# A change to a kernel

A Trainium2 kernel in raw Bass. Each change is traced through the code before it is run; then its result is given, and at the end why.

## The inputs

From the reference program:

~~~python
kernel_name = 'mk_lm_tower_d1_tok_ids768_r4_c4c8c2'
~~~

The reference program's inputs, by name, type and shape:

~~~text
x: int32 [4, 512]
L0_tok_weight: float32 [50257, 192]
L0_attn_qkv_weight: float32 [576, 192]
L0_attn_qkv_bias: float32 [576]
L0_attn_proj_weight: float32 [192, 192]
L0_attn_proj_bias: float32 [192]
L0_ffn_in_weight: float32 [768, 192]
L0_ffn_in_bias: float32 [768]
L0_ffn_out_weight: float32 [768, 192]
~~~

## The kernel

This version passes the check below. Parts that the changes do not touch are left out, as marked.

~~~python
from contextlib import ExitStack
import concourse.bass as bass
from concourse import mybir
F32 = mybir.dt.float32
F32R = mybir.dt.float32r
BF16 = mybir.dt.bfloat16
I32 = mybir.dt.int32
U32 = mybir.dt.uint32
ALU = mybir.AluOpType
ACT = mybir.ActivationFunctionType
AX = mybir.AxisListType
P = 128
HEADS = 12
ALPHA = 0.35
EPS = 1e-5
FOUR_THIRDS_DOWN = 1.3333332538604736
EXPONENT_BITS = 0x7F800000
HPU = 4
TILE_COLS = 32
PARTS = 3
PRODUCTS = 7
Q_PART = (0, 0, 0, 1, 1, 1, 2)
K_PART = (0, 1, 2, 0, 1, 2, 0)
Q_RUNS = ((0, 3, 0, 0), (3, 3, 1, 0), (6, 1, 2, 0))
K_RUNS = ((0, 3, 0, 1), (3, 3, 0, 1), (6, 1, 0, 0))
LEAD = 7
def decoder_layer(nc, x, emb, qkv_w, qkv_b, proj_w, proj_b, ffn_w1, ffn_b1, ffn_w2, out):
    BATCH, SEQ = x.shape
    C = emb.shape[1]
    F = ffn_w1.shape[0]
    HD = C // HEADS
    SCALE = float(HD) ** -0.5
    CH = C // 2
    CB = C - P
    WIDE = P + 2 * CB
    TT = SEQ // P
    NT = BATCH * TT
    GROUPS = HEADS // HPU
    STACK = PRODUCTS * HD
    ROWS = STACK + PARTS
    KT = TT
    FT = F // P
    UNIT_CH = HPU * HD
    UNITS = BATCH * GROUPS
    BLOCKS = (((0, 0), (0, 1)), ((1, 0), (1, 1)), ((0, 2), (1, 2)))
    QKT = len(BLOCKS)
    qk_parts = nc.dram_tensor("qk_parts", [BATCH, QKT, PARTS, P, SEQ], BF16, kind="Internal").ap()
    out_t = out.rearrange("b (p t) c -> b p t c", p=P)
    with ExitStack() as ctx:
        def sb(name, shape, dt=F32):
            return ctx.enter_context(nc.sbuf_tensor(name, shape, dt))
        def sem(name):
            return ctx.enter_context(nc.semaphore(name))
        ps = ctx.enter_context(nc.psum_tensor("ps", [P, 8, 512], F32))
# ... lines 55 to 66 left out
        prob = sb("prob", [P, KT, HPU, SEQ])
        def borrow(kt, at, *shape):
            room = prob[:, kt:kt + 2, :, :].rearrange("p k h n -> p (k h n)")
            return room[:, at:at + shape[0] * shape[1]].rearrange("p (a b) -> p a b", a=shape[0])
# ... lines 71 to 82 left out
        X = [[sb(f"X{i}_{n}", [P, SEQ], F32R) for n in ("hi", "lo", "both")] for i in range(2)]
# ... lines 84 to 86 left out
        qk_scale = sb("qk_scale", [P, QKT])
        xT = sb("xT", [P, 2, BATCH * SEQ])
        attn = xT[:, :, :].rearrange("p a (b c) -> p (a b) c", c=UNIT_CH)[:, 0:UNITS * TT, :].rearrange(
            "p (u t) c -> p u t c", u=UNITS)
        xmax_b = sb("xmax_b", [P, 2, BATCH])
        xmax = sb("xmax", [P, 2])
# ... lines 93 to 100 left out
        inv = sb("inv", [P, 2])
        parts = sb("parts", [P, 2, QKT, PARTS, SEQ], BF16)
        room = parts[:, :, :, :, :].rearrange("p a b c n -> p (a b c n)").bitcast(F32)
        a_cur = room[:, 0:TT * WIDE].rearrange("p (t c) -> p t c", t=TT)
        hid32 = room[:, TT * WIDE:TT * WIDE + 2 * SEQ].rearrange("p (m n) -> p m n", m=2)
        v_all = sb("v_all", [P, BATCH, KT, C])
        QS = [sb(f"QS{g}", [ROWS, HPU, SEQ], BF16) for g in range(GROUPS)]
        KS = [sb(f"KS{g}", [ROWS, HPU, SEQ], BF16) for g in range(GROUPS)]
        VU = [sb(f"VU{g}", [P, KT, HPU, TILE_COLS]) for g in range(GROUPS)]
        ones = sb("ones", [PARTS, SEQ], BF16)
        negmax = sb("negmax", [P, TT, HPU])
        negrest = sb("negrest", [P, TT, HPU])
        mparts = sb("mparts", [P, TT, PARTS, HPU], BF16)
        mrows = sb("mrows", [PARTS * HPU, SEQ], BF16)
        o_sb = z[:, 1, 0:2, :].rearrange("p t c -> p (t c)")
        rden = sb("rden", [P, TT, HPU])
        hid = [sb(f"hid_{n}", [P, FT, SEQ], F32R) for n in ("hi", "lo")]
        newton = sb("newton", [P, 3, NT])
        ids_in = sem("ids_in")
        gathered = [sem(f"gathered{b}") for b in range(BATCH)]
        wq_in, wp_in, w1_in, small_in, w2_in = (sem(n) for n in ("wq_in", "wp_in", "w1_in", "small_in", "w2_in"))
        consts = sem("consts")
        stats_done, aggr_done, rstd_steps, z_done = (sem(n) for n in ("stats_done", "aggr_done", "rstd_steps", "z_done"))
        root_done, wv_in = sem("root_done"), sem("wv_in")
# ... lines 125 to 128 left out
        odd_hi = sem("odd_hi")
        ones_in, far_scaled = sem("ones_in"), sem("far_scaled")
        xmax_steps, xmax_ready, wmax_ready = (sem(n) for n in ("xmax_steps", "xmax_ready", "wmax_ready"))
        xpow_ready, wpow_ready, cs_steps, w_scaled = (sem(n) for n in ("xpow_ready", "wpow_ready", "cs_steps", "w_scaled"))
# ... lines 133 to 139 left out
        vu_ready = sem("vu_ready")
        a_mm, a_read = sem("a_mm"), sem("a_read")
        m_parts, m_turned, m_taken = (sem(n) for n in ("m_parts", "m_turned", "m_taken"))
        b_mm, p_ready = sem("b_mm"), sem("p_ready")
        pv_done = sem("pv_done")
        o_taken, o_turned, rden_ready, attn_ready = (sem(n) for n in ("o_taken", "o_turned", "rden_ready", "attn_ready"))
        a_copied, a_turned, aT_hi, aT_lo, proj_mm, h1_ready = (sem(n) for n in ("a_copied", "a_turned", "aT_hi", "aT_lo", "proj_mm", "h1_ready"))
        stats2, aggr2, eps2, rstd2, z2_done, z_turned, zT_hi, zT_lo = (sem(n) for n in ("stats2", "aggr2", "eps2", "rstd2", "z2_done", "z_turned", "zT_hi", "zT_lo"))
        f1_mm, gelu_done, hid_hi, hid_lo, f2_mm, y_ready, y_out = (sem(n) for n in ("f1_mm", "gelu_done", "hid_hi", "hid_lo", "f2_mm", "y_ready", "y_out"))
        def nat(tile, rows, j, c):
            return tile[0:rows, j, c * P:(c + 1) * P]
# ... lines 151 to 157 left out
        JOB_COLS = 3 * P
        def job_views(n):
            _, _, _, dst, c, col = weight_jobs[n]
            bank = ps[:, 4 + n % 4, 0:JOB_COLS]
            if c is None:
                return (bank.rearrange("p (c n) -> p c n", c=2), *(d[:, :, col:col + C] for d in dst))
            return (bank, *(d[:, c, col:col + JOB_COLS] for d in dst))
        WJ = len(weight_jobs)
        WEIGHTS_AFTER = ((), (4, 5), (6, 7), ())
        QKV_JOBS = 3
        def raw_weights(n):
            room = v_all[:, :, :, :].rearrange("p b t c -> p (b t c)")
            end = BATCH * KT * C - (WJ - 1 - n) * JOB_COLS
            tile = room[:, end - JOB_COLS:end]
            return tile.rearrange("p (c n) -> p c n", c=2) if weight_jobs[n][4] is None else tile
        FILLED = 5 + 2 * QKT + 2 * GROUPS
        LAST = KT * UNITS - 1
        PAIRS = HPU // 2
        Q_DMAS = 16 * (len(Q_RUNS) + len(K_RUNS))
        M_DMAS = 16 * PARTS
        EARLY = ((0,) * (QKT + TT), (0,) * (QKT + TT), (0, 0, 0, 0, 0, 1, 1), (3, 3, 3, 2, 2, 2, 2))
        UNIT_BANKS = HPU * TT
        def max_bank(j, early):
            return j % 2 if early else (0, 1, 7)[(j + (j >= 2)) % 3]
        def wait_apart(engine, semaphore, value):
            engine.wait_ge(semaphore, value)
            engine.sem_inc(passed, 1)
        passed = sem("passed")
        block = ctx.enter_context(nc.Block())
        @block.sync
        def _(sp):
            sp.dma_start(ids[:, :].rearrange("p (b t) -> p b t", t=TT), x.rearrange("b (p t) -> p b t", t=TT)).then_inc(ids_in, 16)
            for tile, halves in enumerate(BLOCKS):
# ... lines 191 to 197 left out
            for tile, halves in enumerate(BLOCKS):
                for half, (side, g) in enumerate(halves):
                    row = side * C + g * UNIT_CH
                    sp.dma_start(qkb[half * UNIT_CH:(half + 1) * UNIT_CH, tile:tile + 1],
                                 qkv_b[row:row + UNIT_CH].rearrange("(h d o) -> d h o", d=HD, o=1),
                                 allow_slow_non_contiguous=True).then_inc(small_in, 16)
            sp.dma_start(vbias[:, :], qkv_b[2 * C:3 * C].rearrange("(a c) -> a c", a=1).broadcast_to([P, C])).then_inc(small_in, 16)
            sp.dma_start(pbias[:, :], proj_b.rearrange("(a c) -> a c", a=1).broadcast_to([P, C])).then_inc(small_in, 16)
            sp.dma_start(b1[:, :], ffn_b1.rearrange("(j p) -> p j", p=P), allow_slow_non_contiguous=True).then_inc(small_in, 16)
            sp.dma_start(w2[:, :, :], ffn_w2.rearrange("(j p) c -> p j c", p=P)).then_inc(w2_in, 16)
            sp.wait_ge(filled, 5)
            for g in range(GROUPS):
                sp.dma_start(KS[g][STACK:ROWS, :, :], ones[:, :].unsqueeze(1).broadcast_to([PARTS, HPU, SEQ])).then_inc(ones_in, 16)
            def store_parts(b, tiles=range(QKT)):
                for tile in tiles:
                    sp.wait_ge(lo_done, QKT * b + tile + 1)
                    sp.dma_start(qk_parts[b, tile].rearrange("n r s -> r n s"), parts[:, b % 2, tile, :, :]).then_inc(stored[b % 2][tile], 16)
            def load_unit(b, g):
                for to, side, (n, count, first, step) in [(QS[g], 0, run) for run in Q_RUNS] + [(KS[g], 1, run) for run in K_RUNS]:
                    tile, half = next((i, j) for i in range(QKT) for j in range(2) if BLOCKS[i][j] == (side, g))
                    rows = slice(half * UNIT_CH, (half + 1) * UNIT_CH)
                    last = first + (count if step else 1)
                    piece = qk_parts[bass.ds(b, 1), tile, first:last, rows, :].rearrange(
                        "o n (d h) s -> (o n) d (h s)", d=HD).broadcast_to([count, HD, HPU * SEQ])
                    sp.dma_start(to[n * HD:(n + count) * HD, :, :].rearrange("r h s -> r (h s)"), piece).then_inc(qk_in[g], 16)
# ... lines 223 to 240 left out
            with sp.Fori(0, BATCH) as b:
                sp.wait_ge(y_ready, 2 + 2 * b + 2)
                sp.dma_start(out_t[bass.ds(b, 1), :, :, :].rearrange("o p t c -> p (o t) c"),
                             h[:, bass.ds(TT * b, TT), :]).then_inc(y_out, 16)
            sp.wait_ge(y_out, 16 * BATCH)
        @block.gpsimd
        def _(gp):
            gp.wait_ge(ids_in, 16)
            def gather(b):
                for t in range(b * TT, (b + 1) * TT):
                    gp.indirect_dma_start(
                        out=h[:, t, :], out_offset=None, in_=emb[:, :],
                        in_offset=bass.IndirectOffsetOnAxis(ap=ids[:, t:t + 1], axis=0),
                    ).then_inc(gathered[b], 16)
            gather(0)
# ... lines 256 to 264 left out
            for n in range(QKV_JOBS, WJ):
                _, hi, lo = job_views(n)
                gp.wait_ge(w_raw_done, n + 1 - QKV_JOBS)
                gp.wait_ge(w_hi_done, n + 1)
                gp.tensor_tensor(lo, raw_weights(n), hi.bitcast(F32), ALU.subtract).then_inc(w_lo_pool, 1)
            gp.wait_ge(wmax_ready, 1)
            gp.wait_ge(filled, 4)
            gp.tensor_tensor(wpow[:, :], wmax[:, :], powers[:, 1, :], ALU.pow).then_inc(wpow_ready, 1)
            gp.wait_ge(xmax_ready, 1)
            gp.tensor_tensor(xpow[:, :], xmax[:, :], powers[:, 0, :], ALU.pow).then_inc(xpow_ready, 1)
            for n in range(QKT * BATCH):
                b, tile = n // QKT, n % QKT
                gp.wait_ge(mid_done, n + 1)
                gp.tensor_tensor(parts[:, b % 2, tile, 2, :], rest[:, tile, :], parts[:, b % 2, tile, 1, :], ALU.subtract).then_inc(lo_done, 1)
            def copy_v(b, g):
                chs = slice(g * UNIT_CH, (g + 1) * UNIT_CH)
                gp.tensor_tensor(
                    VU[g][:, :, :, 0:HD],
                    v_all[:, bass.ds(b, 1), :, chs].rearrange("p o t (h c) -> p (o t) h c", c=HD),
                    vbias[:, chs].rearrange("p (h c) -> p h c", c=HD).unsqueeze(1).broadcast_to([P, KT, HPU, HD]),
                    ALU.add).then_inc(vu_ready, 1)
            gp.wait_ge(v_taken, TT * BATCH)
            gp.wait_ge(filled, FILLED)
            for g in range(GROUPS):
                copy_v(0, g)
            gp.wait_ge(z_done, NT)
            gp.tensor_tensor(h[:, :, :], h[:, :, :], pbias[:, :].unsqueeze(1).broadcast_to([P, NT, C]),
                             ALU.add).then_inc(bias_added, 1)
            gp.wait_ge(w2_in, 16)
            gp.tensor_copy(w2s[0][:, :, :], w2[:, :, :]).then_inc(w2_hi_done, 1)
            gp.wait_ge(w2_hi_done, 1)
            gp.tensor_tensor(w2s[1][:, :, :], w2[:, :, :], w2s[0][:, :, :].bitcast(F32), ALU.subtract).then_inc(w2_lo_done, 1)
            with gp.Fori(1, BATCH) as b:
                for g in range(GROUPS):
                    gp.wait_ge(pv_done, KT + KT * (GROUPS * (b - 1) + g + 1))
                    copy_v(b, g)
            def rstd_of(b):
                wait_apart(gp, aggr2, TT * b + TT)
                gp.tensor_scalar(rstd[:, 0:TT], mv[:, 0:TT, 1], EPS, None, ALU.add).then_inc(eps2, 1)
                gp.wait_ge(eps2, b + 1)
                gp.tensor_tensor(rstd[:, 0:TT], rstd[:, 0:TT], minus_half[:, 0:TT], ALU.pow).then_inc(rstd2, 1)
            def copy_attn(b):
                gp.wait_ge(attn_ready, 1 + GROUPS * (b + 1))
                if not (isinstance(b, int) and b == 0):
                    gp.wait_ge(a_turned, 2 * b)
                rows = attn[:, bass.ds(GROUPS * b, GROUPS), :, :].rearrange("p g t c -> p t g c")
                gp.tensor_copy(a_cur[:, :, 0:P].rearrange("p t (g c) -> p t g c", g=2),
                               rows[:, :, 0:2, :]).then_inc(a_copied, 1)
                gp.tensor_copy(a_cur[:, :, P:WIDE].rearrange("p t (g c) -> p t g c", g=2),
                               rows[:, :, 2:3, :].broadcast_to([P, TT, 2, CB])).then_inc(a_copied, 1)
            def twice(b):
                wait_apart(gp, z2_done, TT * (b + 1))
                gp.tensor_copy(z[:, 0, :, C:WIDE], z[:, 0, :, P:C]).then_inc(z2_twice, 1)
# ... lines 318 to 328 left out
        def _(act):
            def roots(b):
                here = slice(b * TT, (b + 1) * TT)
                act.wait_ge(aggr_done, TT * (b + 1))
                act.activation(root[:, here], mv[:, here, 1], ACT.Sqrt, bias=eps[:, 0:1]).then_inc(root_done, 1)
            def high_weights(jobs):
                for n in jobs:
                    bank, hi, _ = job_views(n)
                    act.wait_ge(w_turned, n + 1)
                    if n >= QKV_JOBS:
                        act.activation(raw_weights(n), bank, ACT.Copy).then_inc(w_raw_done, 1)
                    act.activation(hi, bank, ACT.Copy).then_inc(w_hi_done, 1)
            def twice(b):
                act.wait_ge(z_done, TT * (b + 1))
                act.activation(z[:, b % 2, :, C:WIDE], z[:, b % 2, :, P:C], ACT.Copy).then_inc(z_twice, 1)
# ... lines 344 to 350 left out
            for b in range(BATCH):
# ... lines 352 to 354 left out
                for k in (2 * b, 2 * b + 1):
                    act.wait_ge(turned, k + 1)
                    act.activation(xT[:, k % 2, b * SEQ:(b + 1) * SEQ], ps[:, k % 4, :], ACT.Copy).then_inc(untied, 1)
                high_weights(WEIGHTS_AFTER[b])
            act.wait_ge(qkb_ready, 1)
            act.wait_ge(filled, 5 + 2 * QKT)
            def smooth_hi(b):
                if b >= 2:
                    act.wait_ge(v_mm, TT * (b - 1))
                for c, to in ((0, X[b % 2][0]), (1, X[b % 2][2])):
                    act.activation(to[:, :], xT[:, c, b * SEQ:(b + 1) * SEQ], ACT.Copy,
                                   scale=inv[:, c:c + 1]).then_inc(x_hi_done, 1)
            def max_rows(b, g, first=False):
                act.wait_ge(m_turned, GROUPS * b + g + 1)
                if not first:
                    before = (b, g - 1) if g else (b - 1, GROUPS - 1)
                    act.wait_ge(m_in[before[1]], M_DMAS * (before[0] + 1))
                act.activation(mrows[:, :], ps[0:PARTS * HPU, 7, :].bitcast(BF16)[:, 0:SEQ],
                               ACT.Copy).then_inc(m_taken, 1)
                act.wait_ge(m_taken, GROUPS * b + g + 1)
                for n in range(PARTS):
                    act.dma_start(QS[g][STACK + n:STACK + n + 1, :, :], mrows[n * HPU:(n + 1) * HPU, :]).then_inc(m_in[g], 16)
            def qkv_out(b, first=False):
                for tile in range(QKT):
                    act.wait_ge(qk_mm, QKT * b + tile + 1)
                    if not first:
                        act.wait_ge(lo_done, QKT * (b - 1) + tile + 1)
                    if b >= 2:
# ... lines 383 to 394 left out
            for b in range(BATCH):
                if b + 1 < BATCH:
                    smooth_hi(b + 1)
                qkv_out(b, first=b == 0)
            max_rows(0, 0, first=True)
            def exps(step, kt):
                for pair in range(PAIRS):
                    act.wait_ge(b_mm, PAIRS * step + pair + 1)
                    if pair == 0:
                        act.wait_ge(pv_done, step + 1)
                    act.activation(prob[:, kt, 2 * pair:2 * pair + 2, :],
                                   ps[:, 2 + 2 * pair:4 + 2 * pair, :], ACT.Exp).then_inc(p_ready, 1)
            def out_copy(unit):
                act.wait_ge(pv_done, KT + KT * (unit + 1))
                act.wait_ge(o_turned, 1 + unit)
                act.activation(o_sb[:, :], ps[:, 6, :], ACT.Copy).then_inc(o_taken, 1)
            exps(0, 0)
            def unit_exps(b, g, last=False):
                unit = GROUPS * b + g
                exps(KT * unit + 1, 1)
                exps(KT * unit + 2, 2)
                if not last:
                    nb, ng = (b, g + 1) if g + 1 < GROUPS else (b + 1, 0)
                    max_rows(nb, ng)
                exps(KT * unit + 3, 3)
                if not last:
                    exps(KT * unit + 4, 0)
                out_copy(unit)
# ... lines 423 to 427 left out
            def high(b, buffer, bank, ready, done):
                for c, to in ((0, buffer[0]), (1, buffer[2])):
                    act.wait_ge(ready, 2 * b + c + 1)
                    act.activation(to[:, :], ps[:, bank + c, :], ACT.Copy).then_inc(done, 1)
            def gelus(b):
                act.wait_ge(y_ready, 2 + 2 * b)
                for m in range(FT):
                    act.wait_ge(f1_mm, FT * b + m + 1)
                    if m % 2:
                        act.activation(hid[0][:, m, :], ps[:, 4 + m % 2, :], ACT.Gelu, bias=b1[:, m:m + 1]).then_inc(odd_hi, 1)
                    act.wait_ge(hid_lo, FT * b + m + 1)
                    act.activation(hid32[:, m % 2, :], ps[:, 4 + m % 2, :], ACT.Gelu, bias=b1[:, m:m + 1]).then_inc(gelu_done, 1)
# ... lines 440 to 447 left out
        def _(dve):
# ... lines 449 to 451 left out
            dve.memset(powers[:, 1, :], ALPHA - 1.0).then_inc(filled, 1)
            dve.memset(ones[:, :], 1.0).then_inc(filled, 1)
            for tile, halves in enumerate(BLOCKS):
                for half, (side, _) in enumerate(halves):
                    dve.memset(qk_scale[half * UNIT_CH:(half + 1) * UNIT_CH, tile:tile + 1],
                               1.0 if side else SCALE).then_inc(filled, 1)
            for g in range(GROUPS):
                dve.memset(VU[g][:, :, :, HD:TILE_COLS], 0.0).then_inc(filled, 1)
# ... lines 460 to 462 left out
            def normal(to, rows, t, done):
                dve.tensor_scalar(to[:, 0:C], rows, mv[:, t, 0:1], rstd[:, t:t + 1], ALU.subtract, ALU.mult).then_inc(done, 1)
            def low_weights(n):
                bank, hi, lo = job_views(n)
                dve.wait_ge(w_hi_done, n + 1)
                if n < 2:
                    dve.tensor_reduce(wmax_p[:, 0, n:n + 1], bank, AX.X, ALU.max,
                                      apply_absolute_value=True).then_inc(wmax_steps, 1)
                if n == 2:
                    dve.tensor_reduce(wmax_p[:, 1, :], bank, AX.X, ALU.max,
                                      apply_absolute_value=True).then_inc(wmax_steps, 1)
                dve.tensor_tensor(lo, bank, hi.bitcast(F32), ALU.subtract).then_inc(w_lo_done, 1)
            def largest(b):
                dve.wait_ge(untied, 2 * (b + 1))
                dve.tensor_reduce(xmax_b[:, :, b], xT[:, :, b * SEQ:(b + 1) * SEQ], AX.X, ALU.max,
                                  apply_absolute_value=True).then_inc(xmax_steps, 1)
            for b in range(BATCH):
                here = range(b * TT, (b + 1) * TT)
# ... lines 481 to 503 left out
                if b == 0:
                    for n in range(QKV_JOBS):
                        low_weights(n)
                    dve.wait_ge(wmax_steps, QKV_JOBS)
                    dve.tensor_tensor(wmax[:, :], wmax_p[:, 0, :], wmax_p[:, 1, :], ALU.max).then_inc(wmax_ready, 1)
                    dve.wait_ge(small_in, 16 * 9)
                    dve.tensor_tensor(qkb_s[:, :], qkb[:, :], qk_scale[:, :], ALU.mult).then_inc(qkb_ready, 1)
                else:
                    largest(b - 1)
            largest(BATCH - 1)
            dve.wait_ge(xmax_steps, BATCH)
            dve.tensor_reduce(xmax[:, :], xmax_b[:, :, :], AX.X, ALU.max).then_inc(xmax_ready, 1)
            dve.wait_ge(wpow_ready, 1)
            dve.wait_ge(xpow_ready, 1)
            dve.tensor_tensor(raw[:, :], xpow[:, :], wpow[:, :], ALU.mult).then_inc(cs_steps, 1)
            dve.wait_ge(cs_steps, 1)
            dve.tensor_scalar(raw43[:, :], raw[:, :], FOUR_THIRDS_DOWN, None, ALU.mult).then_inc(cs_steps, 1)
            dve.wait_ge(cs_steps, 2)
            dve.tensor_scalar(cs[:, :].bitcast(U32), raw43[:, :].bitcast(U32), EXPONENT_BITS, None,
                              ALU.bitwise_and).then_inc(cs_steps, 1)
            dve.wait_ge(cs_steps, 3)
            dve.reciprocal(inv[:, :], cs[:, :]).then_inc(cs_steps, 2)
            dve.wait_ge(cs_steps, 5)
            def row_maximum(n, head, t, early=False):
                dve.wait_ge(a_mm, n + 1)
                dve.tensor_reduce(negmax[:, t, head:head + 1], ps[:, max_bank(TT * head + t, early), :], AX.X, ALU.max,
                                  negate=True).then_inc(a_read, 1)
            def split_maximum(unit):
                dve.wait_ge(a_read, HPU * TT * (unit + 1))
                if not (isinstance(unit, int) and unit == 0):
                    dve.wait_ge(m_turned, unit)
                dve.tensor_copy(mparts[:, :, 0, :], negmax[:, :, :]).then_inc(m_parts, 1)
                dve.wait_ge(m_parts, 4 * unit + 1)
                dve.tensor_tensor(negrest[:, :, :], negmax[:, :, :], mparts[:, :, 0, :], ALU.subtract).then_inc(m_parts, 1)
                dve.wait_ge(m_parts, 4 * unit + 2)
                dve.tensor_copy(mparts[:, :, 1, :], negrest[:, :, :]).then_inc(m_parts, 1)
                dve.wait_ge(m_parts, 4 * unit + 3)
                dve.tensor_tensor(mparts[:, :, 2, :], negrest[:, :, :], mparts[:, :, 1, :], ALU.subtract).then_inc(m_parts, 1)
            def smooth_lo(b):
                hi, lo, both = X[b % 2]
                tokens = slice(b * SEQ, (b + 1) * SEQ)
                dve.wait_ge(x_hi_done, 2 * b + 1)
                dve.scalar_tensor_tensor(lo[:, :], xT[:, 0, tokens], inv[:, 0:1], hi[:, :].bitcast(F32),
                                         ALU.mult, ALU.subtract).then_inc(x_lo_done, 1)
                dve.wait_ge(x_hi_done, 2 * b + 2)
                dve.scalar_tensor_tensor(both[CB:P, :], xT[CB:P, 1, tokens], inv[CB:P, 1:2],
                                         both[CB:P, :].bitcast(F32), ALU.mult, ALU.subtract).then_inc(x_lo_done, 1)
            for part in qkvT:
                dve.tensor_scalar(part[:, 0, :], part[:, 0, :].bitcast(F32), cs[:, 0:1], None, ALU.mult).then_inc(w_scaled, 1)
            smooth_lo(0)
            def split(b, tile):
                n = QKT * b + tile + 1
                dve.wait_ge(qk_taken, n)
                dve.wait_ge(hi_done, n)
                dve.tensor_tensor(rest[:, tile, :], qk32[:, tile, :], parts[:, b % 2, tile, 0, :], ALU.subtract).then_inc(rest_done, 1)
                dve.wait_ge(rest_done, n)
                dve.tensor_copy(parts[:, b % 2, tile, 1, :], rest[:, tile, :]).then_inc(mid_done, 1)
            def chunk_maximum(chunk):
                for t in range(TT):
                    row_maximum(TT * chunk + t, chunk % HPU, t, early=True)
            def early_maxima(n, count):
                for i in range(n, n + count):
                    row_maximum(i, i // TT % HPU, i % TT, early=True)
                    if i == HPU * TT - 1:
                        split_maximum(0)
                return n + count
            early = 0
            for b in range(BATCH):
                if b + 1 < BATCH:
                    smooth_lo(b + 1)
                for tile in range(QKT):
                    split(b, tile)
                    early = early_maxima(early, EARLY[b][tile])
                early = early_maxima(early, sum(EARLY[b][QKT:]))
            early_maxima(early, LEAD * TT - early)
            def normalise(unit):
                o = ps[:, 7, :].rearrange("p (t h c) -> p t h c", t=TT, h=HPU)
                dve.wait_ge(o_turned, 1 + unit + 1)
                dve.reciprocal(rden[:, :, :], o[:, :, :, HD:HD + 1].rearrange("p t h o -> p t (h o)")).then_inc(rden_ready, 1)
                dve.wait_ge(rden_ready, unit + 1)
                dve.tensor_tensor(
                    attn[:, bass.ds(unit, 1), :, :].rearrange("p o t (h d) -> p (o t) h d", d=HD), o[:, :, :, 0:HD],
                    rden[:, :, :].unsqueeze(3).broadcast_to([P, TT, HPU, HD]), ALU.mult).then_inc(attn_ready, 1)
            chunk_maximum(LEAD)
            split_maximum(1)
            with dve.Fori(0, UNITS - 2) as unit:
                for n in range(HPU * TT):
                    row_maximum(HPU * TT * (unit + 2) + n, n // TT, n % TT)
                split_maximum(unit + 2)
                normalise(unit)
            def high(b, buffer, bank, ready, done):
                for c, to in ((0, buffer[0]), (1, buffer[2])):
                    dve.wait_ge(ready, 2 * b + c + 1)
                    dve.tensor_copy(to[:, :], ps[:, bank + c, :]).then_inc(done, 1)
            def low(b, buffer, bank, hi_done, done):
                hi, lo, both = buffer
                dve.wait_ge(hi_done, 2 * b + 1)
                dve.tensor_tensor(lo[:, :], ps[:, bank, :], hi[:, :].bitcast(F32), ALU.subtract).then_inc(done, 1)
                dve.wait_ge(hi_done, 2 * b + 2)
                dve.tensor_tensor(both[CB:P, :], ps[CB:P, bank + 1, :], both[CB:P, :].bitcast(F32),
                                  ALU.subtract).then_inc(done, 1)
            def residual(b, bank):
                for i in range(2):
                    rows = h[:, bass.ds(TT * b + 2 * i, 2), :]
                    dve.wait_ge(proj_mm, 2 * b + i + 1)
                    dve.tensor_tensor(rows, ps[:, bank + i, :].rearrange("p (t c) -> p t c", t=2)[:, :, 0:C], rows,
                                      ALU.add).then_inc(h1_ready, 1)
                wait_apart(dve, h1_ready, 2 * b + 2)
                for t in range(TT):
                    dve.bn_stats(stats[:, t, :], h[:, bass.ds(TT * b + t, 1), :].rearrange("p o c -> p (o c)")).then_inc(stats2, 1)
                wait_apart(dve, stats2, TT * b + TT)
                for t in range(TT):
                    dve.bn_aggr(mv[:, t, :], stats[:, t, :]).then_inc(aggr2, 1)
            def second_norm(b):
                dve.wait_ge(rstd2, b + 1)
                for t in range(TT):
                    normal(z[:, 0, t, :], h[:, bass.ds(TT * b + t, 1), :].rearrange("p o c -> p (o c)"), t, z2_done)
            def split_hidden(b, tiles):
                for m in tiles:
                    dve.wait_ge(gelu_done, FT * b + m + 1)
                    if m % 2:
                        dve.wait_ge(odd_hi, FT // 2 * b + m // 2 + 1)
                    else:
                        dve.tensor_copy(hid[0][:, m, :], hid32[:, m % 2, :]).then_inc(hid_hi, 1)
                        dve.wait_ge(hid_hi, FT // 2 * b + m // 2 + 1)
                    dve.tensor_tensor(hid[1][:, m, :], hid32[:, m % 2, :], hid[0][:, m, :].bitcast(F32),
                                      ALU.subtract).then_inc(hid_lo, 1)
            def result(b, i):
                rows = h[:, bass.ds(TT * b + 2 * i, 2), :]
                dve.wait_ge(f2_mm, 2 * b + i + 1)
                dve.tensor_tensor(rows, ps[:, 6 + i, :].rearrange("p (t c) -> p t c", t=2)[:, :, 0:C], rows,
                                  ALU.add).then_inc(y_ready, 1)
# ... lines 636 to 666 left out
        def _(pe):
            mm = pe.matmul
            pe.nop().then_inc(pv_done, KT)
            pe.nop().then_inc(o_turned, 1)
            pe.nop().then_inc(attn_ready, 1)
            pe.nop().then_inc(y_ready, 2)
            pe.nop().then_inc(hid_lo, 2)
            pe.wait_ge(consts, 4)
            def turn_weights(jobs):
                for n in jobs:
                    pe.wait_ge(doubled, (1, 1, 2, 3, 4, 4, 4, 4)[n])
                    if 4 <= n < 4 + QKV_JOBS:
                        pe.wait_ge(w_lo_done, n - 3)
                    if n >= 4 + QKV_JOBS:
                        pe.wait_ge(w_hi_done, n - 3)
                    for src, col in weight_jobs[n][2]:
                        rows = src.shape[0]
                        last = pe.transpose(ps[:, 4 + n % 4, col:col + rows], src, ident[0:rows, 0:rows])
                    last.then_inc(w_turned, 1)
            turn_weights(range(4))
            for b in range(BATCH):
                for c in range(2):
                    k = 2 * b + c
                    if c == 0:
                        pe.wait_ge(z_done, TT * (b + 1))
                    else:
                        pe.wait_ge(z_twice, b + 1)
                    if k >= 4:
                        pe.wait_ge(untied, k - 3)
                    for t in range(TT):
                        last = pe.transpose(ps[:, k % 4, t * P:(t + 1) * P],
                                            z[:, b % 2, t, c * P:(c + 1) * P], ident[:, :])
                    last.then_inc(turned, 1)
                turn_weights(WEIGHTS_AFTER[b])
            def scores_for_max(b, g, head, chunk, tiles, early=False, first=False):
                if head == 0 and 0 in tiles:
                    pe.wait_ge(qk_in[g], Q_DMAS * (b + 1))
                for t in tiles:
                    j = TT * head + t
                    if early or j < 4:
                        if not (first and t < 2):
                            pe.wait_ge(a_read, TT * chunk + t - 1)
                    elif j == 4:
                        pe.wait_ge(m_taken, GROUPS * b + g)
                    else:
                        pe.wait_ge(a_read, TT * chunk + t - 2)
                    mm(ps[:, max_bank(j, early), :], QS[g][0:STACK, head, t * P:(t + 1) * P], KS[g][0:STACK, head, :],
                       start=True, stop=True).then_inc(a_mm, 1)
            def turn_max(unit):
                pe.wait_ge(m_parts, 4 * unit + 4)
                pe.wait_ge(attn_ready, 1 if isinstance(unit, int) and unit == 0 else unit)
                for t in range(TT):
                    last = pe.transpose(ps[0:PARTS * HPU, 7, :].bitcast(BF16)[:, t * P:(t + 1) * P],
                                        mparts[:, t, :, :].rearrange("p a h -> p (a h)"), ident16[:, :])
                last.then_inc(m_turned, 1)
            def scores(b, g, kt, step, pairs=range(PAIRS), first=False):
                if kt == 0 and 0 in pairs:
                    pe.wait_ge(m_in[g], M_DMAS * (b + 1))
                for pair in pairs:
                    if not first:
                        pe.wait_ge(p_ready, PAIRS * (step - 1) + pair + 1)
                    for head in (2 * pair, 2 * pair + 1):
                        last = mm(ps[:, 2 + head, :], KS[g][:, head, kt * P:(kt + 1) * P], QS[g][:, head, :],
                                  start=True, stop=True)
                    last.then_inc(b_mm, 1)
            def weigh(unit, g, kt, first=False):
                pe.wait_ge(p_ready, PAIRS * (KT * unit + kt + 1))
                if kt == 0:
                    pe.wait_ge(vu_ready, unit + 1)
                    pe.wait_ge(o_taken, unit)
                for head in range(HPU):
                    last = mm(ps[head * TILE_COLS:(head + 1) * TILE_COLS, 6, :], VU[g][:, kt, head, :],
                              prob[:, kt, head, :], start=kt == 0, stop=kt == KT - 1)
                last.then_inc(pv_done, 1)
            def turn_out(unit):
                pe.wait_ge(o_taken, unit + 1)
                if isinstance(unit, int) and unit == UNITS - 2:
                    pe.wait_ge(m_taken, UNITS)
                elif isinstance(unit, int) and unit == UNITS - 1:
                    pe.wait_ge(attn_ready, UNITS)
                else:
                    pe.wait_ge(a_read, UNIT_BANKS * (unit + 3) - 2)
                for t in range(TT):
                    last = pe.transpose(ps[:, 7, t * P:(t + 1) * P], o_sb[:, t * P:(t + 1) * P], ident[:, :])
                last.then_inc(o_turned, 1)
            def at(b, g, steps):
                return b + (g + steps) // GROUPS, (g + steps) % GROUPS
            def chunk(b, g, ahead, tiles=range(TT), first=False):
                nb, ng = at(b, g, ahead // HPU)
                if isinstance(nb, int) and nb >= BATCH:
                    return
                early = isinstance(b, int) and HPU * (GROUPS * b + g) + ahead <= LEAD
                scores_for_max(nb, ng, ahead % HPU, HPU * (GROUPS * b + g) + ahead, tiles, early, first)
            def step(b, g, kt):
                unit = GROUPS * b + g
                nb, ng = at(b, g, (kt + 1) // KT)
                more = not (isinstance(nb, int) and nb == BATCH)
                if more:
                    scores(nb, ng, (kt + 1) % KT, KT * unit + kt + 1)
                chunk(b, g, LEAD + kt, (0, 1))
                weigh(unit, g, kt)
                if kt == 1 and not (isinstance(b, int) and unit == UNITS - 1):
                    turn_max(unit + 1)
                chunk(b, g, LEAD + kt, (2, 3))
            def turn(rows, bank, done):
                for c in range(2):
                    for t in range(TT):
                        last = pe.transpose(ps[:, bank + c, t * P:(t + 1) * P], rows[:, t, c * P:(c + 1) * P], ident[:, :])
                    last.then_inc(done, 1)
            def turn_attn(b, bank):
                pe.wait_ge(a_copied, 2 * b + 2)
                if bank:
                    pe.wait_ge(h1_ready, 2 * b)
                turn(a_cur, bank, a_turned)
            def turn_z(b):
                pe.wait_ge(z2_twice, b + 1)
                turn(z[:, 0, :, :], 0, z_turned)
            def project(b, bank):
                pe.wait_ge(aT_lo, 2 * b + 2)
                for t in range(TT):
                    for i, (w, c, n) in enumerate(WX):
                        last = mm(ps[:, bank + t // 2, (t % 2) * 256:(t % 2) * 256 + C],
                                  X[0][n][:, t * P:(t + 1) * P], projT[w][:, c, :], start=i == 0, stop=i == 4)
                    if t % 2:
                        last.then_inc(proj_mm, 1)
            def ffn1(b):
                pe.wait_ge(zT_lo, 2 * b + 2)
                for m in range(FT):
                    if m >= 2:
                        pe.wait_ge(gelu_done, FT * b + m - 1)
                    for i, (w, c, n) in enumerate(WX):
                        last = mm(ps[:, 4 + m % 2, :], w1T[w][:, c, m * P:(m + 1) * P], X[1][n][:, :],
                                  start=i == 0, stop=i == 4)
                    last.then_inc(f1_mm, 1)
            def ffn2(b, half):
                pe.wait_ge(hid_lo, 2 + FT * (b + 1))
                pe.wait_ge(y_ready, 2 * b + half + 1)
                pe.wait_ge(attn_ready, 1 + UNITS)
                for t in (2 * half, 2 * half + 1):
                    for w, n in ((0, 0), (0, 1), (1, 0)):
                        for m in range(FT):
                            last = mm(ps[:, 6 + half, (t % 2) * 256:(t % 2) * 256 + C],
                                      hid[n][:, m, t * P:(t + 1) * P], w2s[w][:, m, :],
                                      start=m + n + w == 0, stop=m == FT - 1 and w == 1)
                last.then_inc(f2_mm, 1)
            def between(step):
                if step == LAST - 6:
                    pe.wait_ge(a_read, TT * HPU * UNITS)
                    turn_attn(0, 0)
                if step == LAST - 5:
# ... lines 817 to 837 left out
            WX = ((0, 0, 0), (0, 0, 1), (1, 0, 0), (0, 1, 2), (1, 1, 2))
# ... lines 839 to 841 left out
            def early_banks(n, count):
                for i in range(n, n + count):
                    chunk(0, 0, i // TT, (i % TT,), first=i < TT)
                return n + count
            early, due = 0, 0
            for b in range(BATCH):
                for tile in range(QKT):
# ... lines 849 to 851 left out
                    for i, (w, c, n) in enumerate(WX):
# ... lines 853 to 862 left out
                        last = mm(ps[:, 2 + tile, :], qkvT[w][:, c, cols], X[b % 2][n][:, :],
                                  start=i == 0, stop=i == 4)
                    last.then_inc(qk_mm, 1)
                    early, due = early_banks(early, due), EARLY[b][tile]
                for t in range(TT):
# ... lines 868 to 872 left out
                    for i, (w, c, x_part) in enumerate(WX):
                        last = mm(ps[:, 5 + t % 3, 0:C], X[b % 2][x_part][:, tok], qkvT[w][:, c, 2 * C:3 * C],
                                  start=i == 0, stop=i == 4)
                    last.then_inc(v_mm, 1)
                    early, due = early_banks(early, due), EARLY[b][QKT + t]
            pe.wait_ge(v_taken, TT * (BATCH - 1) + 3)
# ... lines 879 to 881 left out
            pe.wait_ge(v_taken, TT * BATCH)
            pe.wait_ge(ones_in, 16 * GROUPS)
            scores(0, 0, 0, 0, first=True)
            step(0, 0, 0)
# ... lines 886 to 905 left out
_INS = ['x', 'L0_tok_weight', 'L0_attn_qkv_weight', 'L0_attn_qkv_bias', 'L0_attn_proj_weight', 'L0_attn_proj_bias',
        'L0_ffn_in_weight', 'L0_ffn_in_bias', 'L0_ffn_out_weight']
def kernel(**inputs):
# ... lines 909 to 914 left out
    for name in _INS:
        a = _np.ascontiguousarray(inputs[name])
        arrays[f"in_{name}_dram"] = a
        args.append(nc.dram_tensor(f"in_{name}_dram", a.shape, _mybir.dt.from_np(a.dtype), kind="ExternalInput").ap())
    shape = (*inputs['x'].shape, inputs['L0_tok_weight'].shape[1])
    args.append(nc.dram_tensor("out_0_dram", shape, _mybir.dt.float32, kind="ExternalOutput").ap())
# ... lines 921 to 924 left out
~~~

## The check

Each version is built for the chip and then run in the instruction-level simulator with its race detector on. The run must end, and the outputs must be finite and agree with the reference within bounds. A version can fail by a data race, a semaphore race, a deadlock, NaN or inf, wrong values, a read of memory that it has not written, or a refusal by the build. The simulator fills memory that was never written with NaN and refuses most reads of bytes that still belong to an earlier tile.

## Change 1, to the kernel above

~~~diff
--- before.py
+++ after.py
@@ -107,11 +107,11 @@
         QS = [sb(f"QS{g}", [ROWS, HPU, SEQ], BF16) for g in range(GROUPS)]
         KS = [sb(f"KS{g}", [ROWS, HPU, SEQ], BF16) for g in range(GROUPS)]
         VU = [sb(f"VU{g}", [P, KT, HPU, TILE_COLS]) for g in range(GROUPS)]
-        ones = sb("ones", [PARTS, SEQ], BF16)
-        negmax = sb("negmax", [P, TT, HPU])
+        negmax = sb("negmax", [P, UNITS, TT, HPU])
         negrest = sb("negrest", [P, TT, HPU])
         mparts = sb("mparts", [P, TT, PARTS, HPU], BF16)
         mrows = sb("mrows", [PARTS * HPU, SEQ], BF16)
+        ones = mrows[0:PARTS, :]
         o_sb = z[:, 1, 0:2, :].rearrange("p t c -> p (t c)")
         rden = sb("rden", [P, TT, HPU])
         hid = [sb(f"hid_{n}", [P, FT, SEQ], F32R) for n in ("hi", "lo")]
@@ -177,8 +177,11 @@
         M_DMAS = 16 * PARTS
         EARLY = ((0,) * (QKT + TT), (0,) * (QKT + TT), (0, 0, 0, 0, 0, 1, 1), (3, 3, 3, 2, 2, 2, 2))
         UNIT_BANKS = HPU * TT
+        MAX_SLOT = 6
         def max_bank(j, early):
-            return j % 2 if early else (0, 1, 7)[(j + (j >= 2)) % 3]
+            return j % 2 if early else (0, 1, 7)[(j + (j >= MAX_SLOT)) % 3]
+        def turned_max_bank(unit):
+            return 7 if isinstance(unit, int) and unit in (0, UNITS - 1) else (0, 1, 7)[MAX_SLOT % 3]
         def wait_apart(engine, semaphore, value):
             engine.wait_ge(semaphore, value)
             engine.sem_inc(passed, 1)
@@ -276,6 +279,18 @@
                 b, tile = n // QKT, n % QKT
                 gp.wait_ge(mid_done, n + 1)
                 gp.tensor_tensor(parts[:, b % 2, tile, 2, :], rest[:, tile, :], parts[:, b % 2, tile, 1, :], ALU.subtract).then_inc(lo_done, 1)
+            def split_maximum(unit):
+                minus = negmax[:, bass.ds(unit, 1), :, :].rearrange("p o t h -> p (o t) h")
+                if not (isinstance(unit, int) and unit == 0):
+                    gp.wait_ge(m_turned, unit)
+                wait_apart(gp, a_read, UNIT_BANKS * (unit + 1))
+                gp.tensor_copy(mparts[:, :, 0, :], minus).then_inc(m_parts, 1)
+                wait_apart(gp, m_parts, 4 * unit + 1)
+                gp.tensor_tensor(negrest[:, :, :], minus, mparts[:, :, 0, :], ALU.subtract).then_inc(m_parts, 1)
+                wait_apart(gp, m_parts, 4 * unit + 2)
+                gp.tensor_copy(mparts[:, :, 1, :], negrest[:, :, :]).then_inc(m_parts, 1)
+                gp.wait_ge(m_parts, 4 * unit + 3)
+                gp.tensor_tensor(mparts[:, :, 2, :], negrest[:, :, :], mparts[:, :, 1, :], ALU.subtract).then_inc(m_parts, 1)
             def copy_v(b, g):
                 chs = slice(g * UNIT_CH, (g + 1) * UNIT_CH)
                 gp.tensor_tensor(
@@ -283,6 +298,7 @@
                     v_all[:, bass.ds(b, 1), :, chs].rearrange("p o t (h c) -> p (o t) h c", c=HD),
                     vbias[:, chs].rearrange("p (h c) -> p h c", c=HD).unsqueeze(1).broadcast_to([P, KT, HPU, HD]),
                     ALU.add).then_inc(vu_ready, 1)
+            split_maximum(0)
             gp.wait_ge(v_taken, TT * BATCH)
             gp.wait_ge(filled, FILLED)
             for g in range(GROUPS):
@@ -290,14 +306,17 @@
             gp.wait_ge(z_done, NT)
             gp.tensor_tensor(h[:, :, :], h[:, :, :], pbias[:, :].unsqueeze(1).broadcast_to([P, NT, C]),
                              ALU.add).then_inc(bias_added, 1)
+            split_maximum(1)
             gp.wait_ge(w2_in, 16)
             gp.tensor_copy(w2s[0][:, :, :], w2[:, :, :]).then_inc(w2_hi_done, 1)
             gp.wait_ge(w2_hi_done, 1)
             gp.tensor_tensor(w2s[1][:, :, :], w2[:, :, :], w2s[0][:, :, :].bitcast(F32), ALU.subtract).then_inc(w2_lo_done, 1)
             with gp.Fori(1, BATCH) as b:
                 for g in range(GROUPS):
+                    split_maximum(GROUPS * (b - 1) + g + 2)
                     gp.wait_ge(pv_done, KT + KT * (GROUPS * (b - 1) + g + 1))
                     copy_v(b, g)
+            split_maximum(UNITS - 1)
             def rstd_of(b):
                 wait_apart(gp, aggr2, TT * b + TT)
                 gp.tensor_scalar(rstd[:, 0:TT], mv[:, 0:TT, 1], EPS, None, ALU.add).then_inc(eps2, 1)
@@ -366,10 +385,12 @@
                                    scale=inv[:, c:c + 1]).then_inc(x_hi_done, 1)
             def max_rows(b, g, first=False):
                 act.wait_ge(m_turned, GROUPS * b + g + 1)
-                if not first:
+                if first:
+                    act.wait_ge(ones_in, 16 * GROUPS)
+                else:
                     before = (b, g - 1) if g else (b - 1, GROUPS - 1)
                     act.wait_ge(m_in[before[1]], M_DMAS * (before[0] + 1))
-                act.activation(mrows[:, :], ps[0:PARTS * HPU, 7, :].bitcast(BF16)[:, 0:SEQ],
+                act.activation(mrows[:, :], ps[0:PARTS * HPU, turned_max_bank(GROUPS * b + g), :].bitcast(BF16)[:, 0:SEQ],
                                ACT.Copy).then_inc(m_taken, 1)
                 act.wait_ge(m_taken, GROUPS * b + g + 1)
                 for n in range(PARTS):
@@ -524,21 +545,10 @@
             dve.wait_ge(cs_steps, 3)
             dve.reciprocal(inv[:, :], cs[:, :]).then_inc(cs_steps, 2)
             dve.wait_ge(cs_steps, 5)
-            def row_maximum(n, head, t, early=False):
+            def row_maximum(unit, n, head, t, early=False):
                 dve.wait_ge(a_mm, n + 1)
-                dve.tensor_reduce(negmax[:, t, head:head + 1], ps[:, max_bank(TT * head + t, early), :], AX.X, ALU.max,
+                dve.tensor_reduce(negmax[:, bass.ds(unit, 1), t, head].rearrange("p o -> p o"), ps[:, max_bank(TT * head + t, early), :], AX.X, ALU.max,
                                   negate=True).then_inc(a_read, 1)
-            def split_maximum(unit):
-                dve.wait_ge(a_read, HPU * TT * (unit + 1))
-                if not (isinstance(unit, int) and unit == 0):
-                    dve.wait_ge(m_turned, unit)
-                dve.tensor_copy(mparts[:, :, 0, :], negmax[:, :, :]).then_inc(m_parts, 1)
-                dve.wait_ge(m_parts, 4 * unit + 1)
-                dve.tensor_tensor(negrest[:, :, :], negmax[:, :, :], mparts[:, :, 0, :], ALU.subtract).then_inc(m_parts, 1)
-                dve.wait_ge(m_parts, 4 * unit + 2)
-                dve.tensor_copy(mparts[:, :, 1, :], negrest[:, :, :]).then_inc(m_parts, 1)
-                dve.wait_ge(m_parts, 4 * unit + 3)
-                dve.tensor_tensor(mparts[:, :, 2, :], negrest[:, :, :], mparts[:, :, 1, :], ALU.subtract).then_inc(m_parts, 1)
             def smooth_lo(b):
                 hi, lo, both = X[b % 2]
                 tokens = slice(b * SEQ, (b + 1) * SEQ)
@@ -560,12 +570,10 @@
                 dve.tensor_copy(parts[:, b % 2, tile, 1, :], rest[:, tile, :]).then_inc(mid_done, 1)
             def chunk_maximum(chunk):
                 for t in range(TT):
-                    row_maximum(TT * chunk + t, chunk % HPU, t, early=True)
+                    row_maximum(chunk // HPU, TT * chunk + t, chunk % HPU, t, early=True)
             def early_maxima(n, count):
                 for i in range(n, n + count):
-                    row_maximum(i, i // TT % HPU, i % TT, early=True)
-                    if i == HPU * TT - 1:
-                        split_maximum(0)
+                    row_maximum(i // UNIT_BANKS, i, i // TT % HPU, i % TT, early=True)
                 return n + count
             early = 0
             for b in range(BATCH):
@@ -585,11 +593,9 @@
                     attn[:, bass.ds(unit, 1), :, :].rearrange("p o t (h d) -> p (o t) h d", d=HD), o[:, :, :, 0:HD],
                     rden[:, :, :].unsqueeze(3).broadcast_to([P, TT, HPU, HD]), ALU.mult).then_inc(attn_ready, 1)
             chunk_maximum(LEAD)
-            split_maximum(1)
             with dve.Fori(0, UNITS - 2) as unit:
                 for n in range(HPU * TT):
-                    row_maximum(HPU * TT * (unit + 2) + n, n // TT, n % TT)
-                split_maximum(unit + 2)
+                    row_maximum(unit + 2, UNIT_BANKS * (unit + 2) + n, n // TT, n % TT)
                 normalise(unit)
             def high(b, buffer, bank, ready, done):
                 for c, to in ((0, buffer[0]), (1, buffer[2])):
@@ -703,10 +709,12 @@
                     pe.wait_ge(qk_in[g], Q_DMAS * (b + 1))
                 for t in tiles:
                     j = TT * head + t
-                    if early or j < 4:
+                    if early or j in (0, 1, MAX_SLOT, MAX_SLOT + 1):
                         if not (first and t < 2):
                             pe.wait_ge(a_read, TT * chunk + t - 1)
-                    elif j == 4:
+                    elif j == 2:
+                        pe.wait_ge(attn_ready, GROUPS * b + g - 1)
+                    elif j == MAX_SLOT + 2:
                         pe.wait_ge(m_taken, GROUPS * b + g)
                     else:
                         pe.wait_ge(a_read, TT * chunk + t - 2)
@@ -714,9 +722,12 @@
                        start=True, stop=True).then_inc(a_mm, 1)
             def turn_max(unit):
                 pe.wait_ge(m_parts, 4 * unit + 4)
-                pe.wait_ge(attn_ready, 1 if isinstance(unit, int) and unit == 0 else unit)
+                if isinstance(unit, int) and unit == UNITS - 1:
+                    pe.wait_ge(attn_ready, UNITS - 1)
+                elif not (isinstance(unit, int) and unit == 0):
+                    pe.wait_ge(a_read, UNIT_BANKS * (unit + 1) + MAX_SLOT - 2)
                 for t in range(TT):
-                    last = pe.transpose(ps[0:PARTS * HPU, 7, :].bitcast(BF16)[:, t * P:(t + 1) * P],
+                    last = pe.transpose(ps[0:PARTS * HPU, turned_max_bank(unit), :].bitcast(BF16)[:, t * P:(t + 1) * P],
                                         mparts[:, t, :, :].rearrange("p a h -> p (a h)"), ident16[:, :])
                 last.then_inc(m_turned, 1)
             def scores(b, g, kt, step, pairs=range(PAIRS), first=False):
@@ -765,7 +776,7 @@
                     scores(nb, ng, (kt + 1) % KT, KT * unit + kt + 1)
                 chunk(b, g, LEAD + kt, (0, 1))
                 weigh(unit, g, kt)
-                if kt == 1 and not (isinstance(b, int) and unit == UNITS - 1):
+                if kt == 2 and not (isinstance(b, int) and unit == UNITS - 1):
                     turn_max(unit + 1)
                 chunk(b, g, LEAD + kt, (2, 3))
             def turn(rows, bank, done):
~~~

### Trace

1. The hunks in order.
 - Allocations: `ones` becomes rows 0..2 of `mrows`; `negmax` becomes `[P, UNITS, TT, HPU]`.
 - `MAX_SLOT = 6` changes `max_bank` for late banks; `turned_max_bank` picks bank 7 or bank 0.
 - gpsimd gains `split_maximum` (reads `negmax`, writes `mparts`, `negrest`; semaphores `a_read`, `m_turned`, `m_parts`) and calls it for units 0, 1, then u+2 in the loop, then UNITS-1.
 - ACT `max_rows` waits `ones_in` on the first trip and reads the new bank.
 - DVE loses `split_maximum`; `row_maximum` writes a slot per unit.
 - PE: new waits in `scores_for_max` and `turn_max`, and `turn_max` moves from kt 1 to kt 2.

2. Constants: HPU 4, TT 4, KT 4, three groups, four batches, UNITS 12, UNIT_BANKS 16, SEQ 512. `negmax` grows from 64 to 768 bytes per partition and the 1024 bytes of `ones` go, so space shrinks.

3. Does the alias lose the ones? DVE memsets rows 0..2 of `mrows`; sp waits `filled` 5 and DMAs them to each `KS[g]`, adding 16 each to `ones_in`. The first write by ACT follows `act.wait_ge(ones_in, 16 * GROUPS)`, 48, so all three DMAs have landed. The Trainium skill (DMA page) states that only the full count means that the data has landed, and 48 is the sum of all increments. Later trips wait `m_in` of the preceding unit. Closed.

4. Late banks by hand. j 0..5: 0,1,7,0,1,7. j 6..15: 1,7,0,1,7,0,1,7,0,1. The gap between j=5 and j=6 is bank 0, equal to `(0, 1, 7)[6 % 3]`. The gap after j=15 is bank 7, for `turn_out`.

5. Is each late score bank free? Let n = 16U + j; `a_read >= k` means maxima 0..k-1 are read.
 - j=0 (bank 0) waits n-1, covering the prior unit's j=14; j=1 covers j=15 (bank 1). For U=2 the prior unit is early, with banks j%2, so 14 and 15 are again banks 0 and 1.
 - j=3,4,5 wait n-2, covering j=0,1,2: same banks.
 - j=6 (bank 1) waits n-1, covering j=4; j=7 (bank 7) covers j=5.
 - j=9 to 15 cover j-3, and the banks agree: 9 with 6, 10 with 7, 11 with 8.
 These close. j=2 and j=8 have waits of their own.

6. j=2, bank 7: `attn_ready >= U-1`. The PE nop gives 1 and `normalise(u)` brings it to u+2, so the wait means `normalise(U-3)` has read bank 7. That unit's `turn_out` waited `a_read` 16U-2, past j=13 of unit U-1, the last score there. For U=2 the value 1 comes from the nop alone: who last used bank 7? `turn_max(0)`, read by `max_rows(0, 0)`. `scores(0,0,0,0)` waits `m_in[0]` at 48, raised by DMAs that ACT issues after its own wait on `m_taken`. Closed, and the V outputs of bank 7 lie behind the `v_taken` waits.

7. `turn_max(u)` for u 1..10, bank 0, is issued in step (u-1, kt 2), between tiles j=4,5 and j=6,7 of unit u+1. It waits `a_read >= 16(u+1)+4`, so j=0..3 are read, j=3 being the last in bank 0. For u=1 that is 36, the middle case u=5 is 100, u=10 is 180. The next writer of bank 0 is j=8 of unit u+1, waiting `m_taken >= u+1`, which is `max_rows(u)` done. No DVE or PE access to bank 0 meets the ACT read. The PSUM page warns of collisions by bank and quadrant even for reads; these waits separate them.

8. Unit 11: bank 7, `attn_ready >= 11`, hence `normalise(9)` done. The old line had the same threshold at kt 1. `turn_out(10)` waits `m_taken` 12. `turn_attn(0, 0)` uses banks 0 and 1 at step 41; `a_read` 192 is reached, and bank 0's turned maxima of unit 10 were taken, since j=8 of unit 11 waited `m_taken` 11. Do ACT and PE choose the same bank for unit 11? That needs a Python int at both. The bodies around `unit_exps` and `unit_steps` are partly left out; `last` and the `unit == UNITS - 1` tests show static tails for the last batch. The rest of `between` is partly left out too.

9. Split operands on gpsimd: SBUF only, fp32 to bf16, like the printed lo parts. Op 1 writes `mparts` after `m_turned >= unit`, so the previous transposes have read it, and those followed `m_parts` 4·unit, so `negrest` is also free. Ops 2, 3, 4 wait 4u+1, 4u+2, 4u+3. The GPSIMD page warns that consecutive Pool instructions do not order its cores; every producer here is waited on. `negmax` slots are written once per unit: sixteen entries, all before `a_read` 16(u+1). DVE indices: early i//16, `chunk // HPU` = 1 for chunk 7, then unit+2 up to 11. All twelve slots are filled.

10. Deadlock on gpsimd? `split_maximum(0)` needs `a_read` 16; early maxima reach it without gpsimd work beyond `lo_done`, already issued. `copy_v(0, g)` comes before `split_maximum(1)`, so `weigh(0,0,0)` gets `vu_ready` and chunk 7 can finish to 32. Loop trip u: split u+2 waits `m_turned` u+2 (step (u, kt 2)) and the last tiles of unit u+2 in step (u+1, kt 0), whose `weigh` needs `vu_ready` u+2, given one trip earlier. Trip 0: `weigh(1)` needs 2, already given by the initial three. Then `pv_done` of unit u is reached and `copy_v` serves unit u+3. The last trip, u=8, splits 10; then 11 waits `m_turned` 11 and `a_read` 192, both before the step 41 `turn_attn` that needs `copy_attn`. No cycle.

11. Deadlock from kt 2? ACT runs exps 4u+2, then `max_rows(u+1)`, then exps 4u+3. PE's `weigh(u, kt 2)` needs exps 4u+2, before `max_rows`. `turn_max` follows; step (u, kt 3) then needs `m_in` and exps 4u+3, both downstream of the transposes. j=2 in step (u, kt 1) waits for `normalise(u-1)`, the threshold the old `turn_max` had there. Closed.

12. Removed DVE waits: `rden` is rewritten in `normalise(u)` after `o_turned`; PE had waited `attn_ready` u+1 at j=2 of unit u+2 before `turn_out(u)`, so the previous read is over. Units 10 and 11 are held by `attn_ready` 11 and 12.

13. No fault found. The riskiest access is the turned maxima in bank 0 amid the score rotation, closed by `UNIT_BANKS * (unit + 1) + MAX_SLOT - 2` before and the `m_taken` wait at j=8 after. What remains open is the left-out tails. The forecast is a pass.

Verdict before the run: it passes the check (chance of passing: 85 in 100).

### Result

The version passed the check.

## Why change 1 passed

A near version was refused by the build:

~~~text
AssertionError: ran out of SBUF while allocating tensor hid_lo (dt.float32r[128, 6, 512]); need 12288B, have 12160B (base=217184, top=229344)
  line 930, in kernel: decoder_layer(nc, *args)
  line 117, in decoder_layer: hid = [sb(f"hid_{n}", [P, FT, SEQ], F32R) for n in ("hi", "lo")]
  line 51, in sb: return ctx.enter_context(nc.sbuf_tensor(name, shape, dt))
~~~

From that version to this one:

~~~diff
--- before.py
+++ after.py
@@ -108,9 +108,9 @@
         KS = [sb(f"KS{g}", [ROWS, HPU, SEQ], BF16) for g in range(GROUPS)]
         VU = [sb(f"VU{g}", [P, KT, HPU, TILE_COLS]) for g in range(GROUPS)]
-        ones = sb("ones", [PARTS, SEQ], BF16)
         negmax = sb("negmax", [P, UNITS, TT, HPU])
         negrest = sb("negrest", [P, TT, HPU])
         mparts = sb("mparts", [P, TT, PARTS, HPU], BF16)
         mrows = sb("mrows", [PARTS * HPU, SEQ], BF16)
+        ones = mrows[0:PARTS, :]
         o_sb = z[:, 1, 0:2, :].rearrange("p t c -> p (t c)")
         rden = sb("rden", [P, TT, HPU])
@@ -286,5 +286,5 @@
                 wait_apart(gp, a_read, UNIT_BANKS * (unit + 1))
                 gp.tensor_copy(mparts[:, :, 0, :], minus).then_inc(m_parts, 1)
-                gp.wait_ge(m_parts, 4 * unit + 1)
+                wait_apart(gp, m_parts, 4 * unit + 1)
                 gp.tensor_tensor(negrest[:, :, :], minus, mparts[:, :, 0, :], ALU.subtract).then_inc(m_parts, 1)
                 wait_apart(gp, m_parts, 4 * unit + 2)
@@ -386,5 +386,7 @@
             def max_rows(b, g, first=False):
                 act.wait_ge(m_turned, GROUPS * b + g + 1)
-                if not first:
+                if first:
+                    act.wait_ge(ones_in, 16 * GROUPS)
+                else:
                     before = (b, g - 1) if g else (b - 1, GROUPS - 1)
                     act.wait_ge(m_in[before[1]], M_DMAS * (before[0] + 1))
~~~

The tightest place was SBUF space. `negmax` grows from 4 × 4 × 4 = 64 to 12 × 64 = 768 bytes per partition, 704 more. The near version kept a separate `ones` of 512 × 2 = 1024 bytes and was refused at `hid_lo`: 12288 bytes needed, 12160 left, 128 short. `newton`, 192 bytes, was still to come. The limit comes from the message. The line `ones = mrows[0:PARTS, :]` frees 1024 bytes, which by these sizes, without padding, leaves 896 at `hid_lo` and 704 after `newton`.

The saving makes two uses share bytes: the DMAs into `KS[g]` read the ones, and ACT later overwrites all twelve rows of `mrows`. In the first trip `act.wait_ge(ones_in, 16 * GROUPS)` holds that write until 48, the sum of the three increments. The DMA page of the Trainium skill says that data has landed only at the full count. The DVE memset is ordered too, because sp waits `filled` before it starts those DMAs. Without the new wait the printed lines give ACT no direct order after those reads (not run).

In the bank rotation, turned maxima of units 1 to 10 sit in bank 0. `UNIT_BANKS * (unit + 1) + MAX_SLOT - 2` frees the bank before them, and the `m_taken` wait at j=8 holds the next score.

The trace in hindsight. Steps 2 and 3 decided it: the 1024 bytes of `ones` go against 704 added, and `ones_in` 48 guards the shared rows. Step 2 did not see how near the limit lay; only the message shows it. Step 10 has one false count: `vu_ready` u+2 is "given one trip earlier". Before trip u the count is already u+3; u+2 was reached at the end of trip u-2, or by the initial three copies for u = 0 and 1. The absence of a cycle stands. Step 8 rested partly on left-out tails, for whether ACT and PE pass a Python integer for unit 11, and on the partly left-out `between`; the simulator pass found no fault there, which settles nothing about a chip.

To carry over. When a buffer grows in a nearly full SBUF and another becomes a view to pay for it, add up the bytes both ways, then check that the first overwrite of the shared rows waits for the full count of every DMA that reads them.
